# A change to a kernel

A Trainium2 kernel in Tile. Each change is traced through the code before it is run; then its result is given, and at the end why.

## The reference

~~~python
import numpy as np
import jax
import jax.numpy as jnp
def _softmax(x, axis=-1):
    return jax.nn.softmax(x, axis=axis)
def _gelu(x):
    return jax.nn.gelu(x, approximate=True)
def _silu(x):
    return jax.nn.silu(x)
def _sigmoid(x):
    return jax.nn.sigmoid(x)
def _layernorm(x, axis=-1, eps=1e-5):
    m = jnp.mean(x, axis=axis, keepdims=True)
    v = jnp.var(x, axis=axis, keepdims=True)
    return (x - m) / jnp.sqrt(v + eps)
def _scatter_add(tgt, idx, src, axis=0):
    return tgt.at[idx].add(src)
def _segment_sum(src, seg, n):
    return jax.ops.segment_sum(src, seg, n)
kernel_name = 'mk_conv_preact_d2_conv_nchw48_bc757a'
def setup_inputs(seed: int = 0):
    np.random.seed(seed)
    _w = jnp.asarray
    def _rec_inputs():
        import jax
        import jax.numpy as jnp
        _gk = jax.random.key(seed)
        x = -0.0004039 + 1 * jax.random.normal(jax.random.fold_in(_gk, 1), (32, 48, 64, 128), jnp.float32)
        return x
    x = _rec_inputs()
    def _L0_conv_setup():
        import jax, jax.numpy as jnp
        import numpy as np
        B, C, H, W = (32, 48, 64, 128)
        K = 5
        def _conv1d(x, w, b):
            y = jax.lax.conv_general_dilated(x, w, window_strides=(1,), padding=[(2, 2)], dimension_numbers=('NCH', 'OIH', 'NCH'))
            return y + b[None, :, None]
        key = jax.random.key(seed)
        ks = jax.random.split(key, 7)
        s = 0.02
        return {'x': jax.random.normal(ks[0], (B, C, H, W), dtype=jnp.float32), 'down_w': jax.random.normal(ks[1], (C, C, K), dtype=jnp.float32) * s, 'down_b': jax.random.normal(ks[2], (C,), dtype=jnp.float32) * s, 'right_w': jax.random.normal(ks[3], (C, C, K), dtype=jnp.float32) * s, 'right_b': jax.random.normal(ks[4], (C,), dtype=jnp.float32) * s, 'left_w': jax.random.normal(ks[5], (C, C, K), dtype=jnp.float32) * s, 'left_b': jax.random.normal(ks[6], (C,), dtype=jnp.float32) * s}
    _L0_conv_all = _L0_conv_setup()
    _L0_conv_in = {k: v for k, v in _L0_conv_all.items() if k in ('down_w', 'down_b', 'right_w', 'right_b', 'left_w', 'left_b', )}
    del _L0_conv_all
    def _L1_conv_setup():
        import jax, jax.numpy as jnp
        import numpy as np
        B, C, H, W = (32, 48, 64, 128)
        K = 5
        def _conv1d(x, w, b):
            y = jax.lax.conv_general_dilated(x, w, window_strides=(1,), padding=[(2, 2)], dimension_numbers=('NCH', 'OIH', 'NCH'))
            return y + b[None, :, None]
        key = jax.random.key(seed)
        ks = jax.random.split(key, 7)
        s = 0.02
        return {'x': jax.random.normal(ks[0], (B, C, H, W), dtype=jnp.float32), 'down_w': jax.random.normal(ks[1], (C, C, K), dtype=jnp.float32) * s, 'down_b': jax.random.normal(ks[2], (C,), dtype=jnp.float32) * s, 'right_w': jax.random.normal(ks[3], (C, C, K), dtype=jnp.float32) * s, 'right_b': jax.random.normal(ks[4], (C,), dtype=jnp.float32) * s, 'left_w': jax.random.normal(ks[5], (C, C, K), dtype=jnp.float32) * s, 'left_b': jax.random.normal(ks[6], (C,), dtype=jnp.float32) * s}
    _L1_conv_all = _L1_conv_setup()
    _L1_conv_in = {k: v for k, v in _L1_conv_all.items() if k in ('down_w', 'down_b', 'right_w', 'right_b', 'left_w', 'left_b', )}
    del _L1_conv_all
    return {
        "x": x,
        "L0_conv_down_w": _L0_conv_in["down_w"],
        "L0_conv_down_b": _L0_conv_in["down_b"],
        "L0_conv_right_w": _L0_conv_in["right_w"],
        "L0_conv_right_b": _L0_conv_in["right_b"],
        "L0_conv_left_w": _L0_conv_in["left_w"],
        "L0_conv_left_b": _L0_conv_in["left_b"],
        "L1_conv_down_w": _L1_conv_in["down_w"],
        "L1_conv_down_b": _L1_conv_in["down_b"],
        "L1_conv_right_w": _L1_conv_in["right_w"],
        "L1_conv_right_b": _L1_conv_in["right_b"],
        "L1_conv_left_w": _L1_conv_in["left_w"],
        "L1_conv_left_b": _L1_conv_in["left_b"],
    }
def reference(x, L0_conv_down_w, L0_conv_down_b, L0_conv_right_w, L0_conv_right_b, L0_conv_left_w, L0_conv_left_b, L1_conv_down_w, L1_conv_down_b, L1_conv_right_w, L1_conv_right_b, L1_conv_left_w, L1_conv_left_b):
    import jax
    import jax.numpy as jnp
    def _L0_conv_ref(x, down_w, down_b, right_w, right_b, left_w, left_b):
        import jax, jax.numpy as jnp
        import numpy as np
        B, C, H, W = (32, 48, 64, 128)
        K = 5
        def _conv1d(x, w, b):
            y = jax.lax.conv_general_dilated(x, w, window_strides=(1,), padding=[(2, 2)], dimension_numbers=('NCH', 'OIH', 'NCH'))
            return y + b[None, :, None]
        Bb, Cc, Hh, Ww = x.shape
        def step(w, b):
            def f(carry, inp):
                nxt = inp + _conv1d(carry, w, b)
                return (nxt, nxt)
            return f
        xs = jnp.moveaxis(x, 2, 0)
        d0 = xs[0]
        _, d_rest = jax.lax.scan(step(down_w, down_b), d0, xs[1:])
        D = jnp.concatenate([d0[None], d_rest], 0)
        seq = jnp.concatenate([D[Hh - 3::-1], D[Hh - 1:Hh]], 0)
        u0 = D[Hh - 1]
        _, u_rest = jax.lax.scan(step(down_w, down_b), u0, seq)
        U = jnp.concatenate([u0[None], u_rest], 0)[::-1]
        ws = jnp.moveaxis(jnp.moveaxis(U, 0, 2), 3, 0)
        r0 = ws[0]
        _, r_rest = jax.lax.scan(step(right_w, right_b), r0, ws[1:])
        R = jnp.concatenate([r0[None], r_rest], 0)
        l0 = R[Ww - 1]
        _, l_rest = jax.lax.scan(step(left_w, left_b), l0, R[Ww - 2::-1])
        L = jnp.concatenate([l0[None], l_rest], 0)[::-1]
        return jnp.moveaxis(L, 0, 3)
    def _L1_conv_ref(x, down_w, down_b, right_w, right_b, left_w, left_b):
        import jax, jax.numpy as jnp
        import numpy as np
        B, C, H, W = (32, 48, 64, 128)
        K = 5
        def _conv1d(x, w, b):
            y = jax.lax.conv_general_dilated(x, w, window_strides=(1,), padding=[(2, 2)], dimension_numbers=('NCH', 'OIH', 'NCH'))
            return y + b[None, :, None]
        Bb, Cc, Hh, Ww = x.shape
        def step(w, b):
            def f(carry, inp):
                nxt = inp + _conv1d(carry, w, b)
                return (nxt, nxt)
            return f
        xs = jnp.moveaxis(x, 2, 0)
        d0 = xs[0]
        _, d_rest = jax.lax.scan(step(down_w, down_b), d0, xs[1:])
        D = jnp.concatenate([d0[None], d_rest], 0)
        seq = jnp.concatenate([D[Hh - 3::-1], D[Hh - 1:Hh]], 0)
        u0 = D[Hh - 1]
        _, u_rest = jax.lax.scan(step(down_w, down_b), u0, seq)
        U = jnp.concatenate([u0[None], u_rest], 0)[::-1]
        ws = jnp.moveaxis(jnp.moveaxis(U, 0, 2), 3, 0)
        r0 = ws[0]
        _, r_rest = jax.lax.scan(step(right_w, right_b), r0, ws[1:])
        R = jnp.concatenate([r0[None], r_rest], 0)
        l0 = R[Ww - 1]
        _, l_rest = jax.lax.scan(step(left_w, left_b), l0, R[Ww - 2::-1])
        L = jnp.concatenate([l0[None], l_rest], 0)[::-1]
        return jnp.moveaxis(L, 0, 3)
    def _gn(v, G=16, eps=1e-5):
        B_, C_, H_, W_ = v.shape
        g = v.reshape(B_, G, C_ // G, H_, W_)
        m = jnp.mean(g, axis=(2, 3, 4), keepdims=True)
        s = jnp.var(g, axis=(2, 3, 4), keepdims=True)
        return ((g - m) / jnp.sqrt(s + eps)).reshape(v.shape)
    def _ln_c(v, eps=1e-6):
        m = jnp.mean(v, axis=1, keepdims=True)
        s = jnp.var(v, axis=1, keepdims=True)
        return (v - m) / jnp.sqrt(s + eps)
    def _ln_t(v, eps=1e-5):
        m = jnp.mean(v, axis=-1, keepdims=True)
        s = jnp.var(v, axis=-1, keepdims=True)
        return (v - m) / jnp.sqrt(s + eps)
    def _to_tokens(v):
        B_, C_, H_, W_ = v.shape
        return v.reshape(B_, C_, H_ * W_).transpose(0, 2, 1)
    def _from_tokens(t, like):
        B_, C_, H_, W_ = like.shape
        return t.transpose(0, 2, 1).reshape(B_, C_, H_, W_)
    x = x + _L0_conv_ref(_gn(x), L0_conv_down_w, L0_conv_down_b, L0_conv_right_w, L0_conv_right_b, L0_conv_left_w, L0_conv_left_b)
    x = x + _L1_conv_ref(_gn(x), L1_conv_down_w, L1_conv_down_b, L1_conv_right_w, L1_conv_right_b, L1_conv_left_w, L1_conv_left_b)
    return x
~~~

## The kernel

This version passes the check below. Parts that the changes do not touch are left out, as marked.

~~~python
from contextlib import ExitStack
import concourse.bass as bass
import concourse.tile as tile
from concourse import mybir
from concourse._compat import with_exitstack
F32 = mybir.dt.float32
AF = mybir.ActivationFunctionType
ALU = mybir.AluOpType
C = 48
ODD = 64
P = ODD + C
TAPS = 5
GROUPS = 16
GN_EPS = 1e-5
SIDES = (slice(0, C), slice(ODD, ODD + C))
GB = 8
E8 = 8
FULL = 128
NG = E8 * C // FULL
NQ = 4
LOAD = 16
DOWN, RIGHT, LEFT = range(3)
PIECES = (
    (0, 0, 48, 0, 0),
    (1, 0, 48, 0, 48),
    (2, 0, 32, 0, 96),
    (2, 32, 48, 1, 0),
    (3, 0, 48, 1, 16),
# ... lines 29 to 49 left out
    for e, c0, c1, i, p0 in PIECES:
# ... lines 51 to 56 left out
        at, to, n = mine[0]
# ... lines 58 to 66 left out
PHASES = (
# ... lines 68 to 80 left out
JOINED = (8, 9)
# ... lines 82 to 91 left out
):
    nc = tc.nc
    B, _, H, W = x.shape
    NK = W // E8
    NH = H // E8
    KQ = NK // NQ
    WQ = W // NQ
    N = NK * GB
    RUN = KQ * GB
    LINE = E8 * RUN
    UNIT = NH * LINE
    SLOT = 2 * NG * UNIT
    HALF = H // 2
    NGRP = B // GB
    BN = 512
    CHANNEL = H * W * GB
    PAD = 1024
    WEIGHTS = NG * NG * FULL
    PR = C * H // FULL
    NBN = PR * W // BN
# ... lines 112 to 114 left out
    stat_pool = ctx.enter_context(tc.tile_pool(name="stat", bufs=1))
    dram = ctx.enter_context(tc.tile_pool(name="dram", bufs=1, space=bass.MemoryType.DRAM))
    ps_step = ctx.enter_context(
        tc.tile_pool(name="ps_step", bufs=1, space=bass.MemoryType.PSUM)
    )
    ps_rows = ctx.enter_context(
        tc.tile_pool(name="ps_rows", bufs=1, space=bass.MemoryType.PSUM)
    )
    ps_stat = ctx.enter_context(
        tc.tile_pool(name="ps_stat", bufs=1, space=bass.MemoryType.PSUM)
    )
    def const(shape, name):
        return cpool.tile(shape, F32, tag=name, name=name)
    arena = const([FULL, 3 * SLOT + 4 * UNIT], "arena")
    slot = [arena[:, i * SLOT : (i + 1) * SLOT] for i in range(3)]
    stage = arena[:, 3 * SLOT :].rearrange("p (i n) -> p i n", i=4)
    early = const([FULL, 3 * WEIGHTS + NG * N + BN], "early")
# ... lines 132 to 138 left out
    mask_x = const([FULL, FULL], "mask_x")
    maskp = const([FULL, NG, FULL], "maskp")
# ... lines 141 to 145 left out
    junk = early[:, 3 * WEIGHTS + NG * N :]
# ... lines 147 to 151 left out
    source = [
        [
            dram.tile([E8 * NQ, C, UNIT], F32, tag=f"xin{g}", name=f"xin{g}")
            if g
            else dram.tile([C, H, NQ, LINE], F32, tag=f"xin{g}", name=f"xin{g}")
            for g in range(NGRP)
# ... lines 158 to 168 left out
    spill = [
        dram.tile([2 * NG, FULL, UNIT], F32, tag=f"spill{i}", name=f"spill{i}")
# ... lines 171 to 173 left out
    held = {
        (j, half): dram.tile([NG, FULL, UNIT], F32, tag=f"held{j}{half}", name=f"held{j}{half}")
        for j in HELD
        for half in range(2)
    }
    def by_row(t, e, h0, h1):
        t = t.rearrange("c (i q a e n) -> e a c i q n", i=E8, q=NQ, a=NH, e=E8)[e, h0 // E8]
        t = t[:, h0 % E8 : h0 % E8 + h1 - h0]
        return t.rearrange("c i q n -> c (i q) n")
    def whole_row(t, e, h0, h1):
        t = t.rearrange("c (i a e n) -> e a c i n", i=E8, a=NH, e=E8)[e, h0 // E8]
        return t[:, h0 % E8 : h0 % E8 + h1 - h0]
    def x_by_row(t, e, h0, h1):
        t = t.rearrange("(i q) c (a e n) -> e a c i q n", i=E8, a=NH, e=E8)[e, h0 // E8]
# ... lines 188 to 198 stand in the diff
        t = t[q].rearrange("a (i c) (e n) -> e c (a i) n", i=E8, e=E8)
        return t[e, :, h0:h1]
    def by_unit(t, o, j):
        at = [(o * FULL, 0, FULL)]
        if o == NG - 1:
            at = [(6 * C, 0, 2 * C), (5 * C + C // 3, 2 * C, FULL)]
        t = t[j].rearrange("a m n -> m a n")
        return [(t[r : r + p1 - p0], p0, p1) for r, p0, p1 in at]
    def by_line(t):
        return t.rearrange("p (a n) -> p a n", a=NH)
    def x_put(t, r):
        t = t.rearrange("(i q) c (a n) -> i (c a) q n", i=E8, a=NH)[r % E8]
        return t.rearrange("(p r) q n -> r p q n", r=PR // E8)[r // E8]
    def by_col(t, e, j):
        return t.rearrange("c (i q n) -> i q c n", i=E8, q=NQ)[e, j]
    def part_of_rows(t, e, j):
        return t.rearrange("c (i m q n) -> i q c m n", i=E8, q=NQ, n=RUN)[e, j]
    def dma(dst, src, queue=None):
        (queue or nc.sync).dma_start(dst, src)
# ... lines 218 to 235 left out
    coeffs = {}
# ... lines 237 to 244 left out
        for c0, c1, i, p0, at, to, n in WEIGHT_RUNS:
# ... lines 246 to 264 left out
        for e, c0, c1, o, p0 in PIECES:
# ... lines 266 to 268 left out
    def make_masks():
        blocks(mask_x.rearrange("p (g n) -> p g n", g=GROUPS), E8)
        each = mask_in[:, 0]
        blocks(each.rearrange("p (g n) -> p g n", g=GROUPS), C // GROUPS)
        for e, c0, c1, o, p0 in PIECES:
            nc.gpsimd.tensor_copy(maskp[:, o, p0 : p0 + c1 - c0], each[:, c0:c1])
# ... lines 275 to 283 left out
    def stat_tile(shape, name, key):
        return stat_pool.tile(shape, F32, tag=name, name=f"{name}_{key}")
# ... lines 286 to 289 left out
        key = f"r{pair}"
        mv = stat_tile([FULL, NG, 2, GB, 2], "mv_r", key)
        for s, one in enumerate(stats):
            yield from one(mv[:, :, s], slack)
        mv = mv.rearrange("p o s b t -> p o (s b) t")
        mean_p, var_p = mv[:, :, :, 0], mv[:, :, :, 1]
        ps = ps_stat.tile([FULL, 2 * NG + 2, n], F32, tag="ps_stat", name=f"ps_{key}")
        mean, var = ps[:, 2 : 2 + NG], ps[:, 2 + NG :]
# ... lines 298 to 304 left out
        dev, mean_s, var_s, std = (
            half.rearrange("p (g b) -> p g b", g=NG)
            for t in (stats[1].sum, stats[1].dev2)
            for half in t.rearrange("p (t i) q -> t p (i q)", t=2)
        )
# ... lines 310 to 321 left out
        for _ in range(slack):
# ... lines 323 to 333 left out
        for _ in range(slack):
            yield
        scale, offset = (
            stat_pool.tile([FULL, NG, n], F32, tag=f"{t}{key}", name=f"{t}{key}")
            for t in ("scale", "offset")
        )
# ... lines 340 to 350 left out
    def scaling(key, layer, g, averages, slack=0):
        yield from averages(key, slack)
        mean_p, var_p = averages.result
# ... lines 354 to 356 left out
        ps = ps_stat.tile([FULL, 2 + 2 * NG, GB], F32, tag="ps_stat", name=f"ps_{key}")
        both = ps[:, 2:].rearrange("p (o t) b -> p o t b", t=2)
        var, mean = both[:, :, 0], both[:, :, 1]
# ... lines 360 to 366 left out
        scale, offset = (
            stat_pool.tile(
                [FULL, NG, GB], F32, tag=f"{t}{layer}{g % 2}", name=f"{t}{layer}{g}"
            )
            for t in ("scale", "offset")
        )
        coeffs[layer, g] = scale, offset
        dev = spare[:, 0:1]
# ... lines 375 to 401 left out
        for _ in range(slack):
# ... lines 403 to 405 left out
        var_s = small("var")
        nc.vector.tensor_scalar(var_s, var, GN_EPS, None, ALU.add)
        nc.vector.tensor_copy(mean_s, mean)
        std = small("std")
        nc.scalar.activation(std, var_s, AF.Sqrt)
        yield
        yield
        for _ in range(slack):
            yield
        r0 = std
        nc.vector.reciprocal(r0, std)
        t0 = spare
        pool.tensor_tensor(t0, var_s, r0, ALU.mult)
        pool.tensor_tensor(t0, t0, r0, ALU.mult)
        yield
        pool.tensor_scalar(t0, t0, -0.5, 1.5, ALU.mult, ALU.add)
# ... lines 422 to 427 stand in the diff
            self.mv = stat_tile([FULL, 1, GB, 2], "mv_x", key)
            if nv:
                self.st = stat_tile([FULL, nv, NBN * 6], "bn", key)
            if nv < GB:
                self.sum, self.neg, self.dev2 = (
                    stat_tile([FULL, GB, NBN], f"{n}_x", key)[:, nv:] for n in ("sum", "neg", "dev2")
                )
        def take(self, i, nat, b):
            for n in range(nat.shape[-1] // BN):
                at = slice(6 * (i + n), 6 * (i + n + 1))
                nc.vector.bn_stats(self.st[:, b, at], nat[:, b, n * BN : (n + 1) * BN])
        def aggregate(self, b):
            nc.vector.bn_aggr(self.mv[:, 0, b], self.st[:, b])
        def take_others(self, i, nat):
            k = nat.shape[-1] // BN
            for square in (False, True):
                for b in range(self.nv, GB):
                    for n in range(k):
                        at = b - self.nv, slice(i + n, i + n + 1)
                        piece = nat[:, b, n * BN : (n + 1) * BN]
                        if square:
                            nc.scalar.activation(
# ... lines 450 to 452 left out
                                bias=self.neg[:, at[0], at[1]],
                                accum_out=self.dev2[:, at[0], at[1]],
                            )
                        else:
                            nc.scalar.activation(
# ... lines 458 to 460 left out
                                accum_out=self.sum[:, at[0], at[1]],
# ... lines 462 to 465 left out
        def __call__(self, key, slack):
            mv = self.mv
            pool = nc.gpsimd if slack else nc.vector
            yield
            if self.nv < GB:
                n = GB - self.nv
                mean = stat_tile([FULL, GB], "mean_x", key)[:, 0:n]
                nc.vector.tensor_reduce(mean, self.sum, mybir.AxisListType.X, ALU.add)
                nc.vector.tensor_scalar(mean, mean, 1.0 / (NBN * BN), None, ALU.mult)
                nc.vector.tensor_copy(mv[:, 0, self.nv :, 0], mean)
                yield
                dev = self.neg
                pool.tensor_tensor(
                    dev, dev, mean.unsqueeze(2).to_broadcast([FULL, n, NBN]), ALU.add
                )
                pool.tensor_tensor(dev, dev, dev, ALU.mult)
                yield
                pool.tensor_scalar(self.dev2, self.dev2, 1.0 / BN, None, ALU.mult)
                pool.tensor_tensor(dev, dev, self.dev2, ALU.add)
                for _ in range(slack):
                    yield
                var = stat_tile([FULL, GB], "var_x", key)[:, 0:n]
                nc.vector.tensor_reduce(var, dev, mybir.AxisListType.X, ALU.add)
# ... lines 489 to 494 stand in the diff
        def take(self, j, g, nat, b):
            view = nat.rearrange("p (n b) -> p b n", b=GB)
            nc.vector.bn_stats(self.st[:, g * GB + b, 6 * j : 6 * (j + 1)], view[:, b])
        def __call__(self, mv, slack):
            for g in range(NG):
                for b in range(GB):
                    nc.vector.bn_aggr(mv[:, g, b], self.st[:, g * GB + b])
                yield
    class ResultStatsA:
        def __init__(self, key):
            self.key = key
            self.sum, self.neg, self.dev2 = (
                stat_tile([FULL, NG * GB, NQ], n, key) for n in ("sum", "neg", "dev2")
            )
        def take(self, j, g, nat):
            n = UNIT // GB
            view = nat.rearrange("p (n b) -> p b n", b=GB)
            at = slice(g * GB, (g + 1) * GB)
            for b in range(GB):
                i = g * GB + b
                nc.scalar.activation(
                    junk[:, 0:n], view[:, b], AF.Identity, accum_out=self.sum[:, i, j : j + 1]
                )
            nc.scalar.mul(self.neg[:, at, j], self.sum[:, at, j], -1.0 / n)
            for b in range(GB):
                i = g * GB + b
                nc.scalar.activation(
                    junk[:, 0:n],
                    view[:, b],
                    AF.Square,
                    bias=self.neg[:, i, j : j + 1],
                    accum_out=self.dev2[:, i, j : j + 1],
                )
        def __call__(self, mv, slack):
# ... lines 529 to 537 left out
            dev = self.neg
# ... lines 539 to 547 left out
            flat = sums[:, 1].rearrange("p g b -> p (g b)")
# ... lines 549 to 551 left out
    def flat(b):
        return x[b].rearrange("c h w -> (c h w)").rearrange("(p m) -> p m", p=FULL)
    def take_in(g, r0, nat):
        n = nat.shape[-1] // W
        src = x[g * GB : (g + 1) * GB].rearrange("b c h w -> b (c h w)")
        src = src.rearrange("b (p m) -> p b m", p=FULL)
        dma(nat, src[:, :, r0 * W : (r0 + n) * W])
    def permute(nat, r0, perm, engines):
        rows = perm.shape[-1] // (W * GB)
        src = nat.rearrange("p b (r q k e) -> p r q e k b", q=NQ, k=KQ, e=E8)
        dst = perm.rearrange("p (r q e k b) -> p r q e k b", r=rows, q=NQ, e=E8, b=GB)
        for i in range(rows * NQ):
            r, q = divmod(i, NQ)
            eng = engines[i * len(engines) // (rows * NQ)]
            copy = eng.copy if eng is nc.scalar else eng.tensor_copy
            copy(dst[:, r, q], src[:, r0 + r, q])
    def put_out(g, r, perm):
# ... lines 569 to 578 stand in the diff
        first = k
        while first in JOINED:
            first -= 1
        since = k - first
        turned = (since + 1) // 2 % 2 if h < HALF else since % 2
        c = h % HALF // E8
        return HALF // E8 - 1 - c if turned else c
    def rows_at(k, h0, h1):
        places = sorted(place(k, h) for h in range(h0, h1, E8))
        at = places[0] * E8 + h0 % E8
        assert h0 // HALF == (h1 - 1) // HALF and places[-1] - places[0] == len(places) - 1
        return row_views(k)[h0 // HALF][:, :, at : at + h1 - h0]
    def row(k, h):
        return rows_at(k, h, h + 1)[:, :, 0]
    def move_rows(k, h0, h1, to_dram):
        _, layer, g = PHASES[k]
        t = (ups if to_dram else source)[layer][g]
        for h in range(h0, h1, E8):
            end = min(h1, h + E8)
            view = rows_at(k, h, end)
            for o in range(NG):
                for e, c0, c1, p0 in pieces(o):
                    here = view[p0 : p0 + c1 - c0, o]
                    if to_dram and (layer, g) in WHOLE:
                        dma(whole_row(t, e, h, end)[c0:c1], here)
                        continue
                    here = here.rearrange("p h (q n) -> p (h q) n", q=NQ)
# ... lines 606 to 612 stand in the diff
        if turned:
            for h in range(h0, h1, E8):
                take_rows(k, h, h + E8, o)
            return
        view = rows_at(k, h0, h1)
        for e, c0, c1, p0 in pieces(o):
            here = view[p0 : p0 + c1 - c0, o]
            for q in range(NQ):
                dma(
                    here[:, :, q * RUN : (q + 1) * RUN],
                    by_quarter(source[layer][g], e, h0, h1, q)[c0:c1],
                )
    def scale_rows(k, h0, h1, groups=range(NG)):
        _, layer, g = PHASES[k]
        scale, offset = coeffs[layer, g]
        view = rows_at(k, h0, h1).rearrange("p o h (k b) -> p o b (h k)", b=GB)
        for o in groups:
            for b in range(GB):
                args = view[:, o, b], scale[:, o, b : b + 1], offset[:, o, b : b + 1]
                nc.scalar.activation(
                    args[0], args[0], AF.Identity, bias=args[2], scale=args[1]
                )
    def scale_at_once(k, h0, h1, eng, o0=0, o1=NG):
        _, layer, g = PHASES[k]
        view = rows_at(k, h0, h1)[:, o0:o1]
        view = view.rearrange("p o h (k b) -> p o (h k) b", b=GB)
        for t, op in zip(coeffs[layer, g], (ALU.mult, ALU.add)):
            t = t[:, o0:o1].unsqueeze(2).to_broadcast([FULL, o1 - o0, (h1 - h0) * NK, GB])
            eng.tensor_tensor(view, view, t, op)
# ... lines 642 to 644 left out
    def load_unit(k, j, i):
        _, layer, pair = PHASES[k]
# ... lines 647 to 649 left out
        for e, c0, c1, p0 in pieces(o):
# ... lines 651 to 656 left out
        _, layer, pair = PHASES[k]
        o, half = UNITS[i]
        here, there = quarter(k, 0)[:, half, o], spill[2 * layer + pair][i]
# ... lines 660 to 664 left out
        _, layer, pair = PHASES[k]
# ... lines 666 to 677 left out
    def add_residual(k, j, i, nat, eng=nc.gpsimd):
# ... lines 679 to 682 left out
        _, layer, pair = PHASES[k]
        o, half = UNITS[i]
        for there, p0, p1 in by_unit(source[1][2 * pair + half], o, j):
# ... lines 686 to 692 left out
        src = by_image(quarter(k, j)[:, half, o])
# ... lines 694 to 703 left out
        for n, (e, c0, c1, p0) in enumerate(pieces(o)):
# ... lines 705 to 712 left out
        src = held[j, half].rearrange("o p (a b n) -> (o p a) b n", a=NH, b=GB)
        for n, c0, c1, g, p0 in PIECES:
# ... lines 715 to 717 left out
    def step(key, weights, b_at, src, inp, dst, whole, part, turn=lambda t: t):
        ps = [
            ps_step.tile([FULL, 2 * N], F32, tag=f"step{o}", name=f"step{o}_{key}")
            for o in range(NG)
        ]
# ... lines 723 to 746 left out
        _, layer, g = PHASES[k]
# ... lines 748 to 766 left out
        _, layer, g = PHASES[ku]
# ... lines 768 to 790 left out
        _, layer, pair = PHASES[k]
# ... lines 792 to 830 left out
    def at(t, fn, *args):
        agenda.append((t, len(agenda), fn, args))
# ... lines 833 to 838 left out
    def plan_input(g, times, work, lag, nats, perms):
        stats = InputStats(f"x{g}", 0)
        rows = nats[0].shape[-1] // W
        ahead, pieces_of = len(nats), rows * W // BN
        per = rows * W * GB // perms[0].shape[-1]
        for j, t in enumerate(times):
            nat = nats[j % ahead]
            if g > 1:
                at(t - 5.5, take_in, g, rows * j, nat)
            for i in range(per):
                perm, r = perms[i % len(perms)], i * rows // per
                at(t + i * work / per, permute, nat, r, perm, [nc.gpsimd])
                at(t + i * work / per + 4, put_out, g, rows * j + r, perm)
            at(t + lag, stats.take_others, pieces_of * j, nat)
            if g == 1 and j + ahead < len(times):
                at(t + 7, take_in, g, rows * (j + ahead), nat)
        t += work + lag + (0, 2, 4, 4)[g]
        spread(t, scaling(f"x{g}", 0, g, stats, 0), 1)
    def plan_rows(k, t0, prev):
        layer = PHASES[k][1]
        down, up = (2 if k in JOINED else 1), (2 if k + 1 in JOINED else 1)
        t_up = t0 + down * (H - 1)
        if k == 1:
            ahead, scaled = (-34, -18, -3, 12), (-12, -2, 17, 33)
        elif prev == "cols":
            ahead, scaled = (-28, -12, 4, 20), (-13, 3, 19, 35)
        else:
            ahead, scaled = (-54, -43, 0, 11), (-22, -8, 16, 30)
            if not PHASES[k][1]:
                ahead, scaled = (-36, -26, 0, 11), (-18, -8, 16, 30)
        if k in JOINED:
            for i in range(H // E8):
                h, t = i * E8, t0 + 2 * i * E8
                for o in range(NG):
                    at(t - 34 + 2 * o, take_rows, k, h, h + E8, o)
                at(t - 17, scale_rows, k, h, h + E8)
        elif k:
            for i in range(4):
                if PHASES[k][1]:
                    for o in range(NG):
                        t = t0 + ahead[i] - 2 + 3 * o
                        at(t, take_rows, k, i * LOAD, (i + 1) * LOAD, o)
                else:
                    at(t0 + ahead[i], move_rows, k, i * LOAD, (i + 1) * LOAD, False)
                at(t0 + scaled[i], scale_rows, k, i * LOAD, (i + 1) * LOAD)
        following = PHASES[k + 1][0] == "cols"
        for i in range(H // E8):
            h0 = H - E8 * (i + 1)
# ... lines 887 to 900 left out
    def plan_cols(k, t0, prev):
        _, layer, pair = PHASES[k]
        n = 2 * NG
        after = prev == "cols"
# ... lines 905 to 913 left out
        end = left + W - 1
# ... lines 915 to 923 left out
        stats = None
        if layer == 0:
            stats = ResultStatsV(f"r{2 * pair}"), ResultStatsA(f"r{2 * pair + 1}")
        tiles = [stage[:, i] for i in range(4)]
# ... lines 928 to 966 left out
        if final:
            at(end + 4, last_results, k)
# ... lines 969 to 971 left out
    def last_results(k):
        for i, nat in enumerate(last_tiles(k)):
            perm = (*(stage[:, n] for n in range(4)), *spare_tiles)[i]
            add_residual(k, 0, i, nat, nc.vector)
            permute_unit(k, 0, i, perm, (nc.scalar, nc.gpsimd, nc.vector))
            store_result(k, 0, i, perm)
    starts, end = [], 0
    for k, (kind, *_) in enumerate(PHASES):
        n = (H if kind == "rows" else W) - 1
        starts.append(end - 2 * n if k in JOINED else end)
        end = starts[-1] + (2 if k in JOINED else 1) * n + (2 if k + 1 in JOINED else 1) * n
    for k, (kind, layer, _) in enumerate(PHASES):
        (plan_rows if kind == "rows" else plan_cols)(k, starts[k], PHASES[k - 1][0])
# ... lines 985 to 992 stand in the diff
    times = [starts[2] + 7 + 15 * j for j in range(6)]
    plan_input(3, times, 6, 1, nats, tiles[2:4])
    def more_weights(key, layer, way):
        load_weights(key, layer, way)
    at(starts[1] + 20, load_row_masks)
    at(starts[1] + 40, spread_row_masks)
    at(starts[3] + 50, more_weights, "right", 0, RIGHT)
    at(starts[3] + 54, more_weights, "left", 0, LEFT)
    at(starts[5] + 70, more_weights, "down1", 1, DOWN)
    at(starts[6] + 50, more_weights, "right", 1, RIGHT)
    at(starts[6] + 54, more_weights, "left", 1, LEFT)
    def first_group():
        def aside(dst, src):
            dma(dst, src, nc.scalar)
# ... lines 1007 to 1029 stand in the diff
            for j in range(TAPS):
                d, si = divmod(TAPS - 1 - j, 2)
                to = kernel[0:C, j * C : (j + 1) * C]
                dma(to, w[SIDES[si], 0, DOWN, d, SIDES[0]], nc.scalar if j % 2 else nc.sync)
            dma(kernel[0:C, TAPS * C :], bias[0:C].rearrange("c l k -> c (l k)"), nc.scalar)
        def make_ident():
            nc.vector.memset(shift[:, 0 : 2 * (span + FULL)], 0.0)
            for s, (p0, p1) in enumerate(SETS):
                at = s * (span + FULL)
                whole, part = shift[:, at : at + span], shift[:, at + span : at + span + FULL]
                for t, base in ((whole, start), (part, 2 * C - C // 3)):
                    nc.gpsimd.affine_select(
                        t,
                        t,
                        pattern=[[1, t.shape[-1]]],
# ... lines 1045 to 1052 left out
            for s, (p0, p1) in enumerate(SETS):
                at = s * (span + FULL)
                nc.gpsimd.affine_select(
# ... lines 1056 to 1060 left out
                    base=p1 - 1,
                    channel_multiplier=-1,
                )
        def place_kernel(i):
            ps = ps_rows.tile([FULL, BN], F32, tag=f"rows{i}", name=f"rows{i}")
            todo = [(selects(PIECES[0]), zeros, slice(0, NG * FULL + 6))]
            for piece in PIECES:
                e, c0, c1, o, p0 = piece
                if o == i:
                    m = selects(piece)
                    for run in WEIGHT_RUNS:
                        if run[0:4] == (c0, c1, i, p0):
                            _, _, _, _, at, to, n = run
                            todo.append((m, kernel[:, at : at + n], slice(to, to + n)))
                    tail = slice(NG * FULL, NG * FULL + 6)
                    todo.append((m, kernel[:, TAPS * C :], tail))
            for j, (lhs, rhs, to) in enumerate(todo):
# ... lines 1078 to 1110 stand in the diff
            nc.scalar.copy(
                row_views(0)[0][:, o, s * four : (s + 1) * four],
# ... lines 1113 to 1176 stand in the diff
        while agenda and agenda[0][0] <= t:
            _, _, fn, args = agenda.pop(0)
            in_order(fn, *args)
    for k in range(len(PHASES)):
        for units, one in scans(k):
            catch_up(done)
            in_order(one)
            done += units
    catch_up(float("inf"))
_WAYS = ("down", "right", "left")
def _weights(np, inputs):
    w = np.zeros((P, 2, 3, 3, P), np.float32)
    b = np.zeros((P, 2, 3), np.float32)
    for layer in range(2):
        for way, name in enumerate(_WAYS):
            taps = np.asarray(inputs[f"L{layer}_conv_{name}_w"]).transpose(2, 1, 0)
            bias = np.asarray(inputs[f"L{layer}_conv_{name}_b"])
# ... lines 1194 to 1207 left out
def kernel(**inputs):
# ... lines 1209 to 1216 left out
        nc.dram_tensor(name, a.shape, mybir.dt.from_np(a.dtype), kind="ExternalInput").ap()
        for name, a in arrays.items()
    ]
    args.append(nc.dram_tensor("out_0", x.shape, F32, kind="ExternalOutput").ap())
# ... lines 1221 to 1224 left out
~~~

## The check

Each version is built for the chip and then run in the instruction-level simulator with its race detector on. The run must end, and the outputs must be finite and agree with the reference within bounds. A version can fail by a data race, a semaphore race, a deadlock, NaN or inf, wrong values, a read of memory that it has not written, or a refusal by the build. The simulator fills memory that was never written with NaN and refuses most reads of bytes that still belong to an earlier tile. Tile gives a tile its slot at its first write; tiles of one tag take their slots in the order in which the code first writes them, while other ready work may be reordered; a deadlock over slots is found when the kernel is built.

## Change 1, to the kernel above

~~~diff
--- before.py
+++ after.py
@@ -188,11 +188,6 @@
         return t[:, h0 % E8 : h0 % E8 + h1 - h0].rearrange("c i q n -> c (i q) n")
     def x_by_col(t, e, j):
         return t[e * NQ + j]
-    def natural_row(t, e, h0, h1):
-        return t.rearrange("c h q (e n) -> e c (h q) n", e=E8)[e, :, h0 * NQ : h1 * NQ]
-    def natural_put(t, r):
-        t = t.rearrange("c (a i) q n -> i (c a) (q n)", i=E8)[r % E8]
-        return t.rearrange("(p r) n -> r p n", r=PR // E8)[r // E8]
     def natural_col(t, e, j):
         return t.rearrange("c (a i) q n -> i q c a n", i=E8)[e, j]
     def by_quarter(t, e, h0, h1, q):
@@ -422,6 +417,38 @@
         pool.tensor_tensor(scale, r0, t0, ALU.mult)
         pool.tensor_tensor(offset, mean_s, scale, ALU.mult)
         pool.tensor_scalar(offset, offset, -1.0, None, ALU.mult)
+    def first_scaling(stats, masks, masks_out):
+        key = "x0"
+        mean_p, var_p = stats.mv[:, :, 0], stats.mv[:, :, 1]
+        ps = ps_stat.tile([FULL, 2 + 2 * NG, GB], F32, tag="ps_stat", name=f"ps_{key}")
+        var, mean = ps[:, 2 : 2 + NG], ps[:, 2 + NG :]
+        dev, r0 = (stat_tile([FULL, NG, GB], n, key) for n in ("dev", "std"))
+        dev = dev[0:P, 0]
+        def over_sets(to, weights, rhs):
+            nc.tensor.matmul(to, weights[0:P], rhs, start=True, stop=True)
+        over_sets(ps[0:P, 0], masks, mean_p)
+        for o in range(NG):
+            over_sets(mean[:, o], masks_out[:, o], mean_p)
+        scale, offset = (
+            stat_pool.tile([FULL, NG, GB], F32, tag=f"{t}00", name=f"{t}00")
+            for t in ("scale", "offset")
+        )
+        coeffs[0, 0] = scale, offset
+        far = ps[0:P, 1]
+        nc.vector.tensor_tensor(far, mean_p, ps[0:P, 0], ALU.subtract)
+        nc.vector.tensor_tensor(dev, mean_p, ps[0:P, 0], ALU.subtract)
+        nc.vector.tensor_tensor(far, far, dev, ALU.mult)
+        nc.vector.tensor_tensor(dev, far, var_p, ALU.add)
+        for o in range(NG):
+            over_sets(var[:, o], masks_out[:, o], dev)
+        nc.vector.tensor_scalar(var, var, GN_EPS, None, ALU.add)
+        nc.scalar.activation(r0, var, AF.Sqrt)
+        nc.vector.reciprocal(r0, r0)
+        nc.vector.tensor_tensor(var, var, r0, ALU.mult)
+        nc.vector.tensor_tensor(var, var, r0, ALU.mult)
+        nc.vector.tensor_scalar(var, var, -0.5, 1.5, ALU.mult, ALU.add)
+        nc.vector.tensor_tensor(scale, var, r0, ALU.mult)
+        nc.vector.scalar_tensor_tensor(offset, mean, -1.0, scale, ALU.mult, ALU.mult)
     class InputStats:
         def __init__(self, key, nv):
             self.nv = nv
@@ -489,6 +516,46 @@
                 nc.vector.tensor_scalar(mv[:, 0, self.nv :, 1], var, 1.0 / NBN, None, ALU.mult)
                 yield
             self.result = mv[:, :, :, 0], mv[:, :, :, 1]
+    class FirstStats:
+        def __init__(self, n):
+            key = "x0"
+            self.mv = stat_tile([FULL, 1, GB, 2], "mv_x", key)[0:P, 0]
+            self.nv = 6
+            self.st = stat_tile([FULL, self.nv, n * 6], "bn", key)[0:P]
+            part, neg = (stat_tile([FULL, GB, NBN], f"{t}_x", key) for t in ("sum", "neg"))
+            part, neg = (t.rearrange("p b n -> p (b n)")[0:P] for t in (part, neg))
+            m = (GB - self.nv) * n
+            self.part = part[:, 0 : 3 * m].rearrange("p (b i t) -> p b i t", i=n, t=3)
+            self.neg = neg[:, 0:m].rearrange("p (b i) -> p b i", i=n)
+            nc.vector.memset(self.part[:, :, :, 0], float(BN))
+        def take(self, i, nat):
+            for b in range(self.nv):
+                nc.vector.bn_stats(self.st[:, b, 6 * i : 6 * (i + 1)], nat[0:P, b])
+        def take_others(self, i, nat):
+            others = range(GB - self.nv)
+            for b in others:
+                nc.scalar.activation(
+                    junk[0:P],
+                    nat[0:P, self.nv + b],
+                    AF.Identity,
+                    scale=1.0 / BN,
+                    accum_out=self.part[:, b, i, 1:2],
+                )
+            nc.scalar.mul(self.neg[:, :, i], self.part[:, :, i, 1], -1.0)
+            for b in others:
+                nc.scalar.activation(
+                    junk[0:P],
+                    nat[0:P, self.nv + b],
+                    AF.Square,
+                    bias=self.neg[:, b, i : i + 1],
+                    accum_out=self.part[:, b, i, 2:3],
+                )
+        def aggregate(self):
+            for b in range(GB):
+                st = self.st[:, b] if b < self.nv else self.part[:, b - self.nv]
+                if b >= self.nv:
+                    st = st.rearrange("p i t -> p (i t)")
+                nc.vector.bn_aggr(self.mv[:, b], st)
     class ResultStatsV:
         def __init__(self, key):
             self.st = stat_tile([FULL, NG * GB, NQ * 6], "bn", key)
@@ -569,10 +636,7 @@
         n = perm.shape[-1] // (W * GB)
         for i in range(n):
             one = perm[:, i * W * GB : (i + 1) * W * GB]
-            if g:
-                dma(x_put(source[0][g], r + i), one.rearrange("p (q n) -> p q n", q=NQ))
-            else:
-                dma(natural_put(source[0][g], r + i), one)
+            dma(x_put(source[0][g], r + i), one.rearrange("p (q n) -> p q n", q=NQ))
     def row_views(k):
         return [slot[i].rearrange("p (o h n) -> p o h n", o=NG, h=HALF) for i in slots(k)]
     def place(k, h):
@@ -606,7 +670,7 @@
                     if to_dram:
                         dma(by_row(t, e, h, end)[c0:c1], here)
                     else:
-                        dma(here, (x_by_row if g else natural_row)(t, e, h, end)[c0:c1])
+                        dma(here, x_by_row(t, e, h, end)[c0:c1])
     def take_rows(k, h0, h1, o):
         _, layer, g = PHASES[k]
         turned = h1 - h0 > E8 and place(k, h0) > place(k, h0 + E8)
@@ -985,8 +1049,8 @@
     def wide_nat(i0, n):
         return arena[:, i0 : i0 + GB * n * W].rearrange("p (b m) -> p b m", b=GB)
     tiles = [stage[:, i] for i in range(4)]
-    nats1 = [wide_nat(2 * SLOT + i * UNIT * 2, 4) for i in range(4)]
-    plan_input(1, [starts[0] + 44 + 7.5 * j for j in range(6)], 5, 1, nats1, tiles[2:4])
+    nats1 = [wide_nat(2 * SLOT + i * UNIT * 2, 4) for i in (1, 2, 0, 3)]
+    plan_input(1, [starts[0] + 48 + 7.5 * j for j in range(6)], 5, 1, nats1, tiles[2:4])
     nats = [wide_nat(3 * SLOT, 4)]
     times = [starts[1] + 7 + 15 * j for j in range(6)]
     plan_input(2, times, 6, 1, nats, tiles[2:4])
@@ -1007,23 +1071,29 @@
         shift = wt["left"].rearrange("p i n -> p (i n)")
         start = 7 * C // 3
         span = 2 * FULL + start - C // 3 - ODD
-        SETS = ((0, C), (ODD, ODD + C))
+        SETS = tuple((side.start, side.stop) for side in SIDES)
         def selects(piece, s=0):
             e, c0, c1, o, p0 = piece
             at = s * (span + FULL)
             at += span if c0 and p0 else start - p0 + c0
             return shift[:, at : at + FULL]
-        rows = PR // 2
         four = E8 // 2
         n = W * GB
-        parts = [wide_nat(SLOT + i * SLOT, rows) for i in range(2)]
-        top = wide_nat(3 * SLOT, four)
-        turned = stage[:, 2:4].rearrange("p i n -> p (i n)").rearrange("p (r n) -> p r n", n=n)
-        stats = InputStats("x0", GB)
+        chunks = H // E8
+        slot1, slot2, wide = SLOT, 2 * SLOT, four * n
+        nats = [wide_nat(slot2 + i * wide, four) for i in range(3)]
+        nats += [wide_nat(slot1 + i * wide, four) for i in range(3)]
+        nats += [nats[2], nats[1]]
+        def whole(at):
+            return arena[:, at : at + wide].rearrange("p (r n) -> p r n", n=n)
+        ways = [whole(at) for at in (3 * SLOT, 3 * SLOT + wide, slot2)]
+        turned = [ways[i] for i in (0, 1, 2, 0, 1, 2, 1, 0)]
+        stats = FirstStats(chunks)
         free = WEIGHTS + 2 * n
         zeros = early[:, free : free + NG * FULL + 6]
         free += NG * FULL + 6
         kernel = early[:, free : free + TAPS * C + 6]
+        masks, masks_out = mask_x[:, 0:P], maskp
         def load_kernel():
             nc.vector.memset(kernel, 0.0)
             nc.vector.memset(zeros, 0.0)
@@ -1078,33 +1148,15 @@
                 nc.tensor.matmul(ps[:, to], lhs, rhs, start=j == 0, stop=j == len(todo) - 1)
             nc.scalar.copy(wt["down0"][:, i], ps[:, 0 : NG * FULL])
             nc.scalar.copy(bd[:, i].rearrange("p l k -> p (l k)"), ps[:, NG * FULL :][:, 0:6])
-        free = [
-            row_views(0)[0][:, o, h : h + 8].rearrange("p h n -> p (h n)")
-            for h in (8, 16, 24)
-            for o in range(NG)
-        ]
-        free += [early[:, WEIGHTS + i * n : WEIGHTS + (i + 1) * n] for i in range(2)]
-        free += [turned[:, r] for r in range(four)]
-        order = [*range(0, 4), *range(8, 12), *range(4, 8), *range(16, 20)]
-        order += [*range(12, 16), *range(20, 24)]
-        free += [top.rearrange("p b m -> p (b m)")[:, r * n : (r + 1) * n] for r in range(four)]
-        tiles = free + free[3:]
-        put = [0]
-        def put_rows(*engines):
-            for eng in engines:
-                r, perm = order[put[0]], tiles[put[0]]
-                put[0] += 1
-                permute(parts[r // rows], r % rows, perm, (eng,))
-                put_out(0, r, perm)
         def rows_by_product(s, o):
             ps = ps_rows.tile([FULL, four * N], F32, tag=f"rows{o}", name=f"rows{o}_{s}")
-            src = turned.rearrange("p r (q e n) -> p e r q n", q=NQ, e=E8)
+            src = turned[0].rearrange("p r (q e n) -> p e r q n", q=NQ, e=E8)
             mine = [piece for piece in PIECES if piece[3] == o]
             for i, piece in enumerate(mine):
                 nc.tensor.matmul(
                     ps.rearrange("p (r q n) -> p r q n", r=four, q=NQ),
-                    selects(piece, s),
-                    src[:, piece[0]],
+                    selects(piece, s)[0:P],
+                    src[0:P, piece[0]],
                     start=i == 0,
                     stop=i == len(mine) - 1,
                 )
@@ -1113,64 +1165,113 @@
                 ps.rearrange("p (r n) -> p r n", n=N),
             )
         pool, act = nc.gpsimd, nc.scalar
-        def scale_shared(h0, h1):
-            scale_rows(0, h0, h1, range(1))
-            for o in range(1, NG):
-                scale_at_once(0, h0, h1, pool, o, o + 1)
+        src = x[0:GB].rearrange("b c h w -> c b (h w)")
+        def load(i):
+            for s, (p0, p1) in enumerate(SETS):
+                at = (i * E8 + s * four) * W
+                queue = act if i == 0 and s else nc.sync
+                here = src[:, :, at : at + four * W]
+                dma(nats[i][p0:p1], here, queue)
+                if i in (0, 5) and not s:
+                    dma(nats[i][C:ODD], here[0 : ODD - C], queue)
+        def turn(i, *engines):
+            for r in range(four):
+                engine = engines[r % len(engines)]
+                permute(nats[i][0:P], r, turned[i][0:P, r], (engine,))
+        def move(i):
+            parts = turned[i].rearrange("p r (q e n) -> p e r q n", q=NQ, e=E8)
+            for s, (p0, p1) in enumerate(SETS):
+                h = i * E8 + s * four
+                view = rows_at(0, h, h + four)
+                for e, c0, c1, o, q0 in PIECES:
+                    here = view[q0 : q0 + c1 - c0, o]
+                    dma(
+                        here.rearrange("p h (q n) -> p h q n", q=NQ),
+                        parts[p0 + c0 : p0 + c1, e],
+                    )
+        def put(i):
+            for s, (p0, p1) in enumerate(SETS):
+                h = i * E8 + s * four
+                to = source[0][0][:, h : h + four]
+                dma(to.rearrange("c h q n -> c h (q n)"), turned[i][p0:p1])
+        between = slice(ODD // 2, ODD)
+        load(0)
+        for i in (1, 2):
+            nc.vector.memset(nats[i][between], 0.0)
         load_kernel()
-        src = x[0:GB].rearrange("b c h w -> c b (h w)")
-        queues = (nc.sync, nc.scalar)
-        here = [src[:, :, s * four * W : (s + 1) * four * W] for s in range(2)]
-        for s, (p0, p1) in enumerate(SETS):
-            dma(top[p0:p1], here[s], queues[s])
-        for s, (p0, p1) in enumerate(SETS):
-            dma(top[p1 : p0 + ODD], here[s][0 : ODD - C], queues[s])
-        for i in range(2):
-            for b in range(GB):
-                dma(parts[i][:, b], flat(b)[:, i * rows * W : (i + 1) * rows * W])
+        dma(masks[0:P], mask, nc.scalar)
+        load(1)
+        load(2)
         nc.vector.memset(junk[:, BN - 1 :], 0.0)
         nc.scalar.activation(junk[:, BN - 1 :], junk[:, BN - 1 :], AF.Sqrt)
         make_ident()
-        for r in range(four):
-            permute(top, r, turned[:, r], ((pool, act)[r % 2],))
-        for o in range(NG):
-            rows_by_product(0, o)
-        make_masks()
-        for b in range(GB):
-            stats.take(0, parts[0], b)
-        for o in range(NG):
-            put_rows(pool, act)
-            rows_by_product(1, o)
-        for o in range(NG):
-            put_rows(pool, act)
-            place_kernel(o)
-        for b in range(GB):
-            stats.take(NBN // 2, parts[1], b)
-            stats.aggregate(b)
-        put_rows(act, pool, act)
-        for _ in scaling("x0", 0, 0, stats):
-            pass
+        pool.memset(nats[3][between], 0.0)
+        there = nats[4][between].rearrange("p b n -> p (b n)")
+        act.copy(there, zeros[between, 0:1].to_broadcast(there.shape))
+        for i in range(3, 6):
+            load(i)
+        place_kernel(0)
+        turn(0, pool, act)
+        place_kernel(1)
+        place_kernel(2)
+        stats.take(0, nats[0])
+        stats.take_others(0, nats[0])
+        turn(1, pool)
+        stats.take(1, nats[1])
+        stats.take_others(1, nats[1])
+        rows_by_product(0, 0)
+        turn(2, pool, act)
+        stats.take(2, nats[2])
+        stats.take_others(2, nats[2])
+        load(6)
+        load(7)
+        rows_by_product(0, 1)
+        for i in range(3, 6):
+            stats.take(i, nats[i])
+            stats.take_others(i, nats[i])
+            for j in ((2, 3), (4,), (5,))[i - 3]:
+                rows_by_product(*divmod(j, NG))
+        for e, c0, c1, o, q0 in PIECES:
+            pool.tensor_copy(masks_out[0:P, o, q0 : q0 + c1 - c0], masks[0:P, c0:c1])
+        for i in range(6, chunks):
+            stats.take(i, nats[i])
+            stats.take_others(i, nats[i])
+        move(1)
+        put(0)
+        stats.aggregate()
+        first_scaling(stats, masks, masks_out)
         scale_at_once(0, 0, 2, nc.vector)
         scale_at_once(0, 2, 4, nc.vector)
-        put_rows(pool, act, pool)
-        move_rows(0, 8, 12, False)
-        put_rows(pool, act, pool, act, pool, act)
-        scale_shared(8, 12)
-        for h in (12, 16, 20, 24, 32, 40, 48, 56):
-            end = h + (four if h < 24 else E8)
-            move_rows(0, h, end, False)
-            if h < 40:
-                scale_shared(h, end)
+        scale_rows(0, 8, 16)
+        put(1)
+        move(2)
+        put(2)
+        turn(3, pool)
+        turn(4, pool)
+        move(3)
+        put(3)
+        turn(5, pool)
+        turn(7, pool)
+        move(4)
+        put(4)
+        turn(6, pool)
+        for i in (5, 6):
+            move(i)
+            put(i)
         take_in(1, 0, nats1[0])
+        move(7)
+        take_in(1, four, nats1[1])
+        put(7)
     in_order(first_group)
-    for h in (4, 6):
-        for o in range(NG):
-            at(starts[0] + h - 3, scale_at_once, 0, h, h + 2, nc.vector, o, o + 1)
-    at(starts[0] + 10, scale_rows, 0, 40, 48)
-    for j in range(1, 4):
-        at(starts[0] + 22 + j, take_in, 1, 4 * j, nats1[j])
-    at(starts[0] + 26, scale_at_once, 0, 48, 56, nc.gpsimd)
-    at(starts[0] + 33, scale_at_once, 0, 56, 64, nc.gpsimd)
+    for i in range(2 * NG):
+        j, o = divmod(i, NG)
+        h = E8 // 2 + 2 * j
+        at(starts[0] + i, scale_at_once, 0, h, h + 2, nc.vector, o, o + 1)
+    at(starts[0] + 12, make_masks)
+    for i in range(2, H // E8):
+        at(starts[0] + E8 * i - 11, scale_rows, 0, E8 * i, E8 * (i + 1))
+    for j in (2, 3):
+        at(starts[0] + 25 + 4 * j, take_in, 1, 4 * j, nats1[j])
     agenda.sort(key=lambda a: a[:2])
     done = 0
     def catch_up(t):
~~~

### Trace

1. The diff, hunk by hunk.
 - `natural_row` and `natural_put` are removed.
 - `first_scaling` is added: one `ps_stat` tile, stat tags `dev` and `std`, `coeffs[0, 0]`.
 - `FirstStats` is added: tags `mv_x`, `bn`, `sum_x`, `neg_x`.
 - `put_out` and `move_rows` lose their group 0 branches.
 - `nats1` is reordered to `(1, 2, 0, 3)`, and the first time in `plan_input(1, ...)` goes from 44 to 48.
 - `first_group` is rewritten: eight chunks over slots 1 and 2 and `stage`, masks from `mask`, `make_masks` moved to the agenda at `starts[0] + 12`.
 - The row scaling of phase 0 and the `take_in` calls get new times.

2. Constants. W=128, H=64, NK=16, KQ=4, RUN=32, LINE=256, UNIT=2048, NG=3, SLOT=12288, PR=24, NBN=6. The arena is 36864+8192=45056 floats. `wide`=4096, so three chunks fill slot 2 (24576..36864), three fill slot 1 (12288..24576), and `ways` are 36864, 40960 and 24576. All lie inside the arena.

3. Does any chunk buffer get overwritten while live? `turn(2)` writes `ways[2]`, which is `nats[0]`; `turn(0)` and both takes of chunk 0 come earlier. `load(6)` and `load(7)` reuse `nats[2]` and `nats[1]` after their turns and takes. `turn(3)` reuses `ways[0]` after the last `rows_by_product` and `put(0)`; `turn(4)` follows `move(1)` and `put(1)`; `turn(5)` follows `move(2)` and `put(2)`; `turn(7)` follows `put(3)`; `turn(6)` follows `put(4)`. `move(4)` can land in slot 1 because `turn(5)`, the last reader there, is already issued (`slots` itself is left out). Tile orders these by its tracked accesses.

4. Who writes partitions 48..64, which fall between the sides? Chunks 0 and 5 get them by the extra DMA; 1 and 2 by the memset of partitions 32..64 before their loads; 3 by the GpSimd memset; 4 by the copy of `zeros`, set in `load_kernel`. Chunks 6 and 7 inherit the gaps of `nats[2]` and `nats[1]`. No unwritten partition enters the matmuls with K=112.

5. Are the statistics well formed? `st` is 6×48=288 floats, the same as the former 8×36. `part` takes 3×16=48 of 8×6=48 floats and `neg` 16. The triples are 512, the mean by `scale=1.0 / BN`, and the sum of squared deviations. The Trainium skill does not say what layout bn_aggr takes; nothing printed contradicts count, mean, sum. The contents of `mask` are in left-out lines.

6. Is `first_scaling` legal? The tile is 8×8 fp32, 256 bytes, inside a bank. Each matmul is its own group with `start=True`, which clears bits and leaves data, so neighbours in the bank survive. `tensor_tensor(far, mean_p, ps[0:P, 0], ...)`, `far` with `dev`, `var` with `r0`, and `mean` with `scale` each take one PSUM input, within the PSUM page's limit for VectorE. The algebra gives one Newton step on 1/sqrt(var+eps), then offset = -mean·scale. Sound.

7. Do the moves cover phase 0? Rows 0..8 come from `rows_by_product` with (s,o) = (0,0), (0,1), (0,2), (1,0), (1,1), (1,2). Rows 8..64 come from `move(1)` to `move(7)`. Scaling: rows 0..4 and 8..16 in `first_group`; rows 4..8 in six calls at 0..5; `scale_rows` for i=2 at 5, i=3 at 13, up to i=7 at 45. Each row is scaled once and before the scan needs it. `put` writes every row of `source[0][0]` in `[C, H, NQ, LINE]` form.

8. `make_masks` at time 12 replaces `mask_x` and `maskp`. Their next printed need is the scaling for x1, far later. Where `mask_in` lives is left out.

9. Does the delay of 4 in `plan_input(1, ...)` still meet its reader? In `plan_input`, rows=512//128=4 and per=4·128·8//2048=2. The permuted pieces go out at `at(t + i * work / per + 4, put_out, ...)` with work=5. For j=5, t=48+37.5=85.5. Piece i=0 goes out at 89.5 and i=1 at 85.5+2.5+4=92.0.

10. The reader. `starts[0]`=0 and `starts[1]`=63+63=126, since 0 and 1 are not in `JOINED`. For `k == 1`, `ahead[0]` is -34. In the `elif k` branch with layer 0, `at(t0 + ahead[i], move_rows, k, 0, 16, False)` falls at 126-34=92. The two times are equal. (`PHASES` is left out; the branch reserved for k 1 and the `x1` input plan fit group 1 of layer 0. The same pattern holds for k=2: the last put at starts[1]+82+3+4=89 precedes the move at 90.)

11. Which runs first on the tie? `at` stores `len(agenda)` and `agenda.sort(key=lambda a: a[:2])` breaks ties by that index. The loop calling `plan_rows` stands before `plan_input(1, ...)`, so `move_rows` has the smaller index, and `catch_up` pops it first. Before the change the last put was at 81.5+2.5+4=88, four units earlier.

12. Does that read need the missing piece? The late `put_out(1, 22, perm)` writes natural rows 22 and 23 of each partition. Natural row 24p+22 for p=2 is 70, that is channel 1, h=6. Likewise h=14 and others among 0..16. `x_by_row` in `move_rows` reads all 48 channels for h 0..16, so it reads `xin1` at places no instruction has yet written. Tile follows traced order, so it makes the later put wait for the read, not the read for the put. No second load of those rows is printed.

13. Consequence. Those DRAM bytes are unwritten and filled with NaN. `scale_rows` at 126-12=114 multiplies them, and the recurrence of group 1 mixes them through the matmuls over all channels. The DRAM tile is this tile's own, not an earlier one's, so an ownership refusal is not the natural stop.

14. Weighing. The reworked first group holds together on buffers, PSUM operands and coverage. The certain fault on every schedule is the tie at 92, where the read of `xin1` precedes its last store. The forecast is NaN turning up in group 1; a report of an unwritten read is the second likeliest form.

Verdict before the run: it produces NaN or inf (chance of passing: 8 in 100).

### Result

The version produced NaN or inf.

~~~text
NonfiniteError: xin1_81 has 4096 nan elements, 8.333333333333332%
~~~

## Trying a fix

Steps 9 to 12 found it. The read of 8 rows in 48 channels holds 49152 elements of `xin1`; rows 22 and 23 leave 16·2·128 = 4096 unwritten, exactly the message's twelfth. Starting `plan_input(1, ...)` at 47 puts the last store at 91, before the read.

~~~diff
--- before.py
+++ after.py
@@ -1051,5 +1051,5 @@
     tiles = [stage[:, i] for i in range(4)]
     nats1 = [wide_nat(2 * SLOT + i * UNIT * 2, 4) for i in (1, 2, 0, 3)]
-    plan_input(1, [starts[0] + 48 + 7.5 * j for j in range(6)], 5, 1, nats1, tiles[2:4])
+    plan_input(1, [starts[0] + 47 + 7.5 * j for j in range(6)], 5, 1, nats1, tiles[2:4])
     nats = [wide_nat(3 * SLOT, 4)]
     times = [starts[1] + 7 + 15 * j for j in range(6)]
~~~

The last `put_out` now precedes the `move_rows` at 92, so the read depends on a traced write. Loads at 33 and 37 still precede their permutes, buffer rotation keeps its order, and the scaling starts at 92.5, ahead of its use at 114. Groups 2 and 3 keep their store at 89 before a read at 90. What remains is a later fault, in values or in left-out lines, that the NaN stop hid. Chance of passing: 88 in 100.

The patched version passed the check.

The run confirms for the simulator (no chip was tried) that starting at 47 cures the fault: the last store at 91 is traced before the read at 92. One unit of the change's four-unit delay is given up. The stores at 89 and reads at 90 that the forecast gives groups 2 and 3 count from `starts[1]` and `starts[2]`, each the start of the phase before the one that reads the group, and rest on the left-out `PHASES`; the pass contradicts neither.

## Why change 1 failed

The rule is Tile's: dependencies follow traced order, so a store traced after a read waits for that read and cannot feed it. Agenda times set that order here. In the first kernel the last `put_out` stood at 88, and four units of slack protected the same lines. A chip would be harmed too (not run): the same order reads whatever DRAM held.

The trace in hindsight. Steps 9 to 12 decided it: the tie, the sort index and the rows of the last piece. Step 10 rests on the left-out `PHASES` for the group, which the name `xin1` confirms. Its sum `starts[1]+82+3+4=89` for k=2 is false as written: 89 counts from `starts[1]`, so with `starts[1]`=126 the store falls at 215, and the read still comes one unit later. Step 13 traced the NaN on through `scale_rows`; the message names it already at `xin1`. The patched version, with only the start of `plan_input(1, ...)` moved, passes, and so settles for the simulator the doubts of step 5 about the aggregate layout and `mask`, of step 3 about `slots`, and of step 8 about `mask_in`.

To carry over. When a change shifts the times of writers or readers on a sorted agenda, compare, for the bytes that they share, the last writer's time with that of the first reader that needs its data, and on a tie follow the sort key to see which is traced first.
